# Reworked startup order, three T slots, a longer PE warm-up and a split final unit in the conditional-matrix residual kernel

A Trainium2 kernel in raw Bass, reviewed for correctness before it was run.

## The reference

~~~python
import numpy as np
import jax
import jax.numpy as jnp
def _softmax(x, axis=-1):
    return jax.nn.softmax(x, axis=axis)
def _gelu(x):
    return jax.nn.gelu(x, approximate=True)
def _silu(x):
    return jax.nn.silu(x)
def _sigmoid(x):
    return jax.nn.sigmoid(x)
def _layernorm(x, axis=-1, eps=1e-05):
    m = jnp.mean(x, axis=axis, keepdims=True)
    v = jnp.var(x, axis=axis, keepdims=True)
    return (x - m) / jnp.sqrt(v + eps)
def _scatter_add(tgt, idx, src, axis=0):
    return tgt.at[idx].add(src)
def _segment_sum(src, seg, n):
    return jax.ops.segment_sum(src, seg, n)
kernel_name = 'mk_cond_resid_d1_seqx_r2_a8e0ed'
def setup_inputs(seed: int=0):
    np.random.seed(seed)
    _w = jnp.asarray
    def _rec_inputs():
        import jax
        import jax.numpy as jnp
        _rk = jax.random.key(seed)
        x = -0.0001546 + 1 * jax.random.normal(jax.random.fold_in(_rk, 1), (8, 512, 512), jnp.float32)
        _lenS = 512 - jax.random.randint(jax.random.fold_in(_rk, 7), (8,), 0, max(1, 512 // 4) + 1, jnp.int32)
        _lenS2 = 512 - jax.random.randint(jax.random.fold_in(_rk, 8), (8,), 0, max(1, 512 // 4) + 1, jnp.int32)
        itok_B_1_98 = jax.random.randint(jax.random.fold_in(_rk, 11), (8,), 1, 99, jnp.int32)
        return (x, itok_B_1_98)
    x, itok_B_1_98 = _rec_inputs()
    def _L0_cond_setup():
        import jax, jax.numpy as jnp
        import numpy as np
        B = 128
        D = 512
        K = 100
        key = jax.random.key(seed)
        kx, kt, ks = jax.random.split(key, 3)
        x = jax.random.normal(kx, (B, D, D), dtype=jnp.float32)
        T = jax.random.normal(kt, (K, D, D), dtype=jnp.float32)
        fwd_steps = jax.random.randint(ks, (B,), 1, K + 1, dtype=jnp.int64)
        return {'x': x, 'fwd_steps': fwd_steps, 'T': T}
    _L0_cond_all = _L0_cond_setup()
    _L0_cond_in = {k: v for k, v in _L0_cond_all.items() if k in ('T',)}
    del _L0_cond_all
    return {'x': x, 'itok_B_1_98': itok_B_1_98, 'L0_cond_T': _L0_cond_in['T']}
def reference(x, itok_B_1_98, L0_cond_T):
    import jax
    import jax.numpy as jnp
    def _L0_cond_ref(x, fwd_steps, T):
        import jax, jax.numpy as jnp
        import numpy as np
        B = 128
        D = 512
        K = 100
        Tb = T[fwd_steps - 1]
        return jnp.einsum('bij,bjk->bik', Tb, x)
    x = x + _L0_cond_ref(x, itok_B_1_98, L0_cond_T)
    return x
_drawn_inputs = setup_inputs
def setup_inputs(seed=0):
    import zlib
    import numpy as np
    out = dict(_drawn_inputs(seed))
    spreads = {}
    factors = {}
    for name, (base, spread) in spreads.items():
        noise = np.random.default_rng([zlib.crc32(name.encode()), seed]).standard_normal(out[name].shape)
        drawn = base * np.exp(spread * noise) if base else spread * noise
        out[name] = jnp.asarray(drawn.astype(out[name].dtype))
    for name, factor in factors.items():
        out[name] = (out[name] * factor).astype(out[name].dtype)
    return out
~~~

## The kernel before

This version passed the check below.

~~~python
import concourse.bass as bass
from concourse import mybir
from contextlib import ExitStack
def cond_resid(nc, x, itok, T, out):
    fp32 = mybir.dt.float32
    fp32r = mybir.dt.float32r
    ALU = mybir.AluOpType
    COPY = mybir.ActivationFunctionType.Copy
    B, D, _ = x.shape
    K = T.shape[0]
    P = 128
    N = D // P
    Q = 32
    G = P // Q
    UNITS = B * N
    PAIRS = UNITS // 2
    X_SLOTS, T_SLOTS, X_SETS, T_SETS, OUT_SLOTS = 4, 2, 3, 4, 2
    RADIX = 4096.0
    LEAN = 1.0 - 0.5 / RADIX
    BY_PE = [N] + [1] * (B - 1)
    WARM = 6
    x_part = x.rearrange("b (p u) k -> b p u k", u=N)
    out_part = out.rearrange("b (p u) k -> b p u k", u=N)
    T_rows = T.rearrange("t (p n) j -> t p n j", n=N)
    T_part = T.rearrange("t (m q n) (g c) -> t n g q m c", n=N, q=Q, g=G)
    itok_row = itok.rearrange("(a b) -> a b", a=1)
    ctx = ExitStack()
    with ctx:
        sb = lambda name, shape, dt: ctx.enter_context(nc.sbuf_tensor(name, shape, dt))
        ps = lambda name, shape: ctx.enter_context(nc.psum_tensor(name, shape, fp32))
        sem = lambda name: ctx.enter_context(nc.semaphore(name))
        x_sb = [sb(f"x_sb{s}", [P, N, D], fp32) for s in range(X_SLOTS)]
        T_sb = [sb(f"T_sb{s}", [P, N, D], fp32) for s in range(T_SLOTS)]
        xH = [sb(f"xH{s}", [P, N, D], fp32r) for s in range(X_SETS)]
        xL = [sb(f"xL{s}", [P, N, D], fp32r) for s in range(X_SETS)]
        xD = [sb(f"xD{s}", [P, N, D], fp32r) for s in range(X_SETS)]
        TH_r = [sb(f"TH_r{s}", [P, 2, N, P], fp32r) for s in range(T_SETS)]
        TL = [sb(f"TL{s}", [P, 2, N, P], fp32r) for s in range(T_SETS)]
        TD_r = [sb(f"TD_r{s}", [P, 2, N, P], fp32r) for s in range(T_SETS)]
        out_sb = [sb(f"out_sb{s}", [P, N, D], fp32) for s in range(OUT_SLOTS)]
        eye = sb("eye", [P, P], fp32)
        turned = ps("turned", [P, 2, N, P])
        xH_copy = ps("xH_copy", [P, 2, D])
        same = [ps(f"same{i}", [P, D]) for i in range(2)]
        diff = [ps(f"diff{i}", [P, D]) for i in range(2)]
        eye_step = sem("eye_step")
        x_loaded = [sem(f"x_loaded{s}") for s in range(X_SLOTS)]
        first_x_loaded = [sem(f"first_x_loaded{n}") for n in range(N)]
        T_loaded = [[sem(f"T_loaded{s}_{n}") for n in range(N)] for s in range(T_SLOTS)]
        turned_by_pe = sem("turned_by_pe")
        turned_by_dve = sem("turned_by_dve")
        TH_ready = sem("TH_ready")
        TL_ready = sem("TL_ready")
        TD_ready = sem("TD_ready")
        xH_ready = sem("xH_ready")
        xH_copied = sem("xH_copied")
        first_xL_ready = sem("first_xL_ready")
        xL_ready = sem("xL_ready")
        xD_ready = sem("xD_ready")
        same_ready = sem("same_ready")
        seeded = sem("seeded")
        diff_ready = sem("diff_ready")
        sum_ready = sem("sum_ready")
        stored = [sem(f"stored{s}") for s in range(OUT_SLOTS)]
        last_stored = sem("last_stored")
        block = ctx.enter_context(nc.Block())
        def single_units(k):
            return [2, 3] if k == 0 else []
        def T_pairs(k):
            return [p for p in [k + 2] if p < PAIRS]
        def x_halves(k):
            return [h for h in [k + 2] if h < 2 * B]
        def by_pe(U):
            return U % N < BY_PE[U // N]
        def turns_by_pe(U):
            return sum(by_pe(V) for V in range(U))
        def turns_by_dve(U):
            return U - turns_by_pe(U)
        def wait_turned(eng, U):
            eng.wait_ge(turned_by_pe, turns_by_pe(U))
            if turns_by_dve(U):
                eng.wait_ge(turned_by_dve, turns_by_dve(U))
        def wait_T_loaded(eng, U):
            b, n = U // N, U % N
            s = b % T_SLOTS
            before = sum(1 if by_pe(c * N + n) else G for c in range(s, b + 1, T_SLOTS))
            eng.wait_ge(T_loaded[s][n], 16 * before)
        def half(tiles, h):
            return tiles[h // 2 % X_SETS][:, 2 * (h % 2):2 * (h % 2) + 2]
        def load_x(eng, b, tiles=slice(0, N)):
            eng.dma_start(x_sb[b % X_SLOTS][:, tiles], x_part[b, :, tiles]).then_inc(x_loaded[b % X_SLOTS], 16)
        def load_T(eng, t, b):
            s = b % T_SLOTS
            for n in range(N):
                if by_pe(b * N + n):
                    eng.dma_start(T_sb[s][:, n], T_rows[bass.ds(t, 1), :, n].rearrange("a p j -> (a p) j")
                                  ).then_inc(T_loaded[s][n], 16)
                else:
                    for g in range(G):
                        eng.dma_start(T_sb[s][g * Q:(g + 1) * Q, n].rearrange("q (m c) -> q m c", m=G),
                                      T_part[bass.ds(t, 1), n, g].rearrange("a q m c -> (a q) m c")
                                      ).then_inc(T_loaded[s][n], 16)
        def store(eng, b, tiles, done):
            eng.dma_start(out_part[b, :, tiles], out_sb[b % OUT_SLOTS][:, tiles]).then_inc(done, 16)
        def matrix(eng, b):
            t = eng.value_load(itok_row[0:1, bass.ds(b, 1)]) - 1
            t = t + (t < 0) * K
            t = t * (t > 0)
            t = t + (t > K - 1) * (K - 1 - t)
            return eng.snap(t, min_val=0, max_val=K - 1)
        @block.sync
        def _(sp):
            for b in range(B):
                t = matrix(sp, b)
                if b >= T_SLOTS:
                    wait_turned(sp, (b - T_SLOTS + 1) * N)
                load_T(sp, t, b)
            for n in range(2, N):
                sp.wait_ge(sum_ready, (B - 1) * N + n + 1)
                store(sp, B - 1, slice(n, n + 1), last_stored)
            sp.wait_ge(last_stored, 16 * (N - 1))
            for s in range(OUT_SLOTS):
                sp.wait_ge(stored[s], 16 * ((B - 2 - s) // OUT_SLOTS + 1))
        @block.scalar
        def _(act):
            def cut_first_x(u):
                act.wait_ge(first_x_loaded[u], 16)
                nc.scalar.activation(xH[0][:, u], x_sb[0][:, u], COPY, scale=LEAN).then_inc(xH_ready, 1)
            def cut_x_half(h):
                b = h // 2
                act.wait_ge(x_loaded[b % X_SLOTS], 32 if b == 1 else 16 * ((b - 1) // X_SLOTS + 1) + 16 * (b % X_SLOTS == 1))
                if b >= X_SETS:
                    act.wait_ge(same_ready, (b - X_SETS + 1) * N)
                i = 2 * (h % 2)
                nc.scalar.activation(half(xH, h), x_sb[b % X_SLOTS][:, i:i + 2], COPY, scale=LEAN).then_inc(xH_ready, 2)
            def copy_xH_half(h):
                act.wait_ge(xH_ready, 2 * h + 2)
                if h:
                    act.wait_ge(xD_ready, 2 * h)
                nc.scalar.activation(xH_copy[:], half(xH, h).bitcast(fp32), COPY).then_inc(xH_copied, 2)
            def cut_T(U):
                wait_turned(act, U + 1)
                if U >= 2:
                    act.wait_ge(TL_ready, U - 1)
                nc.scalar.activation(TH_r[U // 2][:, U % 2], turned[:, U % 2], COPY, scale=LEAN / RADIX).then_inc(TH_ready, 1)
            def cut_T_pair(p):
                wait_turned(act, 2 * p + 2)
                if p >= T_SETS:
                    act.wait_ge(same_ready, 2 * (p - T_SETS) + 2)
                    act.wait_ge(TD_ready, 2 * (p - T_SETS) + 2)
                nc.scalar.activation(TH_r[p % T_SETS][:], turned[:], COPY, scale=LEAN / RADIX).then_inc(TH_ready, 2)
            def seed(U):
                act.wait_ge(same_ready, U + 1)
                if U >= 2:
                    act.wait_ge(sum_ready, U - 1)
                nc.scalar.activation(diff[U % 2][:], same[U % 2][:], COPY, scale=-(RADIX + 1.0)).then_inc(seeded, 1)
            for n in range(N):
                act.dma_start(x_sb[0][:, n], x_part[0, :, n]).then_inc(first_x_loaded[n], 16)
            for u in range(N):
                cut_first_x(u)
            cut_T(0)
            for i in (0, 2):
                load_x(act, 1, slice(i, i + 2))
            copy_xH_half(0)
            cut_T(1)
            copy_xH_half(1)
            for k in range(PAIRS):
                b = k // 2
                seed(2 * k)
                for U in single_units(k)[:1]:
                    cut_T(U)
                for h in x_halves(k):
                    if k:
                        cut_x_half(h)
                if k % 2 == 0 and b and b + 2 < B:
                    if b >= 2:
                        act.wait_ge(sum_ready, (b - 1) * N)
                    load_x(act, b + 2)
                for p in T_pairs(k):
                    if k:
                        cut_T_pair(p)
                seed(2 * k + 1)
                if k % 2 == 0 and b:
                    act.wait_ge(sum_ready, b * N)
                    store(act, b - 1, slice(0, N), stored[(b - 1) % OUT_SLOTS])
                for U in single_units(k)[1:]:
                    cut_T(U)
                for h in x_halves(k):
                    if not k:
                        cut_x_half(h)
                    copy_xH_half(h)
                for p in T_pairs(k):
                    if not k:
                        cut_T_pair(p)
                if k == 1:
                    load_x(act, 2)
            act.wait_ge(sum_ready, (B - 1) * N + 2)
            store(act, B - 1, slice(0, 2), last_stored)
        @block.gpsimd
        def _(pool):
            nc.gpsimd.memset(eye[:], 0.0).then_inc(eye_step, 1)
            pool.wait_ge(eye_step, 1)
            nc.gpsimd.affine_select(out=eye[:], in_=eye[:], compare_op=ALU.not_equal, fill=1.0,
                                    base=0, pattern=[[-1, P]], channel_multiplier=1).then_inc(eye_step, 1)
            def cut_x_half(h):
                b, i = h // 2, 2 * (h % 2)
                pool.wait_ge(xH_ready, 2 * h + 2)
                nc.gpsimd.tensor_tensor(half(xL, h), x_sb[b % X_SLOTS][:, i:i + 2], half(xH, h).bitcast(fp32),
                                        ALU.subtract).then_inc(xL_ready, 2)
            def cut_T(U):
                pool.wait_ge(TL_ready, U + 1)
                nc.gpsimd.tensor_tensor(TD_r[U // 2][:, U % 2], TH_r[U // 2][:, U % 2].bitcast(fp32),
                                        TL[U // 2][:, U % 2].bitcast(fp32), ALU.subtract).then_inc(TD_ready, 1)
            def cut_T_pair(p):
                s = p % T_SETS
                pool.wait_ge(TL_ready, 2 * p + 2)
                if p >= T_SETS:
                    pool.wait_ge(diff_ready, 2 * (p - T_SETS) + 2)
                nc.gpsimd.tensor_tensor(TD_r[s][:], TH_r[s][:].bitcast(fp32), TL[s][:].bitcast(fp32), ALU.subtract
                                        ).then_inc(TD_ready, 2)
            cut_T(0)
            cut_T(1)
            for k in range(PAIRS):
                for U in single_units(k):
                    cut_T(U)
                for h in x_halves(k):
                    cut_x_half(h)
                for p in T_pairs(k):
                    cut_T_pair(p)
        @block.vector
        def _(dve):
            def first_xL(u):
                dve.wait_ge(xH_ready, u + 1)
                nc.vector.tensor_tensor(xL[0][:, u], x_sb[0][:, u], xH[0][:, u].bitcast(fp32), ALU.subtract
                                        ).then_inc(first_xL_ready, 1)
            def cut_x_half(h):
                if h < 2:
                    dve.wait_ge(first_xL_ready, 2 * h + 2)
                else:
                    dve.wait_ge(xL_ready, 2 * h - N + 2)
                dve.wait_ge(xH_copied, 2 * h + 2)
                if h // 2 >= X_SETS:
                    dve.wait_ge(diff_ready, (h // 2 - X_SETS + 1) * N)
                nc.vector.scalar_tensor_tensor(half(xD, h), half(xL, h).bitcast(fp32), -RADIX, xH_copy[:],
                                               ALU.mult, ALU.add).then_inc(xD_ready, 2)
            def turn(U):
                b, n = U // N, U % N
                wait_T_loaded(dve, U)
                dve.wait_ge(TL_ready, U - 1)
                nc.vector.transpose(turned[:, U % 2].rearrange("p u (m q) -> p m u q", q=Q),
                                    T_sb[b % T_SLOTS][:, n].rearrange("p (m c u) -> p m u c", c=Q, u=N)
                                    ).then_inc(turned_by_dve, 1)
            def turn_pair(p):
                for U in (2 * p, 2 * p + 1):
                    if not by_pe(U):
                        turn(U)
            def cut_T(U):
                dve.wait_ge(TH_ready, U + 1)
                nc.vector.scalar_tensor_tensor(TL[U // 2][:, U % 2], TH_r[U // 2][:, U % 2].bitcast(fp32), -RADIX,
                                               turned[:, U % 2], ALU.mult, ALU.add).then_inc(TL_ready, 1)
            def cut_T_pair(p):
                s = p % T_SETS
                dve.wait_ge(TH_ready, 2 * p + 2)
                nc.vector.scalar_tensor_tensor(TL[s][:], TH_r[s][:].bitcast(fp32), -RADIX, turned[:],
                                               ALU.mult, ALU.add).then_inc(TL_ready, 2)
            def sum_up(U):
                b, n = U // N, U % N
                dve.wait_ge(diff_ready, U + 1)
                if n == 0 and b >= OUT_SLOTS:
                    dve.wait_ge(stored[b % OUT_SLOTS], 16 * (b // OUT_SLOTS))
                nc.vector.tensor_tensor(out_sb[b % OUT_SLOTS][:, n], x_sb[b % X_SLOTS][:, n], diff[U % 2][:],
                                        ALU.subtract).then_inc(sum_ready, 1)
            for u in range(N):
                first_xL(u)
            cut_T(0)
            cut_x_half(0)
            cut_T(1)
            cut_x_half(1)
            for k in range(PAIRS):
                for p in T_pairs(k):
                    if k:
                        turn_pair(p)
                if k:
                    sum_up(2 * k - 1)
                for U in single_units(k)[:1]:
                    cut_T(U)
                for p in T_pairs(k):
                    if k:
                        cut_T_pair(p)
                sum_up(2 * k)
                for U in single_units(k)[1:]:
                    cut_T(U)
                for h in x_halves(k):
                    cut_x_half(h)
                for p in T_pairs(k):
                    if not k:
                        turn_pair(p)
                        cut_T_pair(p)
            sum_up(UNITS - 1)
        @block.tensor
        def _(pe):
            def warm_up():
                for i in range(2):
                    for j in range(N):
                        nc.tensor.matmul(diff[i][:, j * P:(j + 1) * P], eye[:], eye[:], start=(j == 0), stop=(j == N - 1))
                for _ in range(WARM):
                    nc.tensor.matmul(same[1][:, 0:P], eye[:], eye[:], start=True, stop=True)
            def turn(U):
                s, n = U // N % T_SLOTS, U % N
                wait_T_loaded(pe, U)
                if U >= 2:
                    pe.wait_ge(TL_ready, U - 1)
                rows = T_sb[s][:, n].rearrange("p (c j) -> p j c", j=N)
                for j in range(N):
                    done = nc.tensor.transpose(turned[:, U % 2, j], rows[:, j], eye[:])
                done.then_inc(turned_by_pe, 1)
            def turn_pair(p):
                for U in (2 * p, 2 * p + 1):
                    if by_pe(U):
                        turn(U)
            def multiply_same(U):
                b, n = U // N, U % N
                p, i, s = U // 2 % T_SETS, U % 2, b % X_SETS
                if U >= 2:
                    pe.wait_ge(seeded, U - 1)
                pe.wait_ge(TH_ready, U + 1)
                for j in range(N):
                    if n == 0:
                        pe.wait_ge(xH_ready, b * N + j + 1)
                    nc.tensor.matmul(same[U % 2][:], TH_r[p][:, i, j], xH[s][:, j], start=(j == 0), stop=False)
                pe.wait_ge(TL_ready, U + 1)
                for j in range(N):
                    if n == 0 and b == 0:
                        pe.wait_ge(first_xL_ready, j + 1)
                    elif n == 0:
                        pe.wait_ge(xL_ready, (b - 1) * N + j + 1)
                    done = nc.tensor.matmul(same[U % 2][:], TL[p][:, i, j], xL[s][:, j], start=False, stop=(j == N - 1))
                done.then_inc(same_ready, 1)
            def multiply_diff(U):
                b, n = U // N, U % N
                p, i, s = U // 2 % T_SETS, U % 2, b % X_SETS
                pe.wait_ge(seeded, U + 1)
                pe.wait_ge(TD_ready, U + 1)
                for j in range(N):
                    if n == 0:
                        pe.wait_ge(xD_ready, b * N + j + 1)
                    done = nc.tensor.matmul(diff[U % 2][:], TD_r[p][:, i, j], xD[s][:, j], start=False,
                                            stop=(j == N - 1), skip_group_check=True)
                done.then_inc(diff_ready, 1)
            pe.wait_ge(eye_step, 2)
            warm_up()
            turn(0)
            turn(1)
            for k in range(PAIRS):
                for p in T_pairs(k):
                    if k:
                        turn_pair(p)
                multiply_same(2 * k)
                for U in single_units(k)[:1]:
                    turn(U)
                if k:
                    multiply_diff(2 * k - 1)
                multiply_same(2 * k + 1)
                for U in single_units(k)[1:]:
                    turn(U)
                multiply_diff(2 * k)
                for p in T_pairs(k):
                    if not k:
                        turn_pair(p)
            multiply_diff(UNITS - 1)
def kernel(x, itok_B_1_98, L0_cond_T):
    import numpy as np
    import concourse.bacc as bacc
    from concourse.bass_utils import run_bass_kernel_spmd
    nc = bacc.Bacc("TRN2", target_bir_lowering=False, num_devices=1)
    arrays, args = {}, []
    for name, a in (("x", x), ("itok", itok_B_1_98), ("T", L0_cond_T)):
        arrays[name] = np.ascontiguousarray(a)
        args.append(nc.dram_tensor(name, arrays[name].shape, mybir.dt.from_np(arrays[name].dtype),
                                   kind="ExternalInput").ap())
    out = nc.dram_tensor("out", arrays["x"].shape, mybir.dt.float32, kind="ExternalOutput").ap()
    cond_resid(nc, *args, out)
    return run_bass_kernel_spmd(nc, [arrays], core_ids=[0]).results[0]["out"]
~~~

## The change

The change shortens the head and tail of the pipeline. A third T slot is added, the second batch's matrix is turned wholly on TensorE, x[1] is loaded in four pieces from SP, and the first cuts, turns and xD halves are interleaved more tightly, with extra matmuls to keep the PE warm. The last unit's diff product is computed in two column halves, so that its subtraction and store can begin while the second half is still being multiplied. The arithmetic is meant to be unchanged.

~~~diff
--- before.py
+++ after.py
@@ -13,13 +13,14 @@
     Q = 32
     G = P // Q
     UNITS = B * N
     PAIRS = UNITS // 2
-    X_SLOTS, T_SLOTS, X_SETS, T_SETS, OUT_SLOTS = 4, 2, 3, 4, 2
+    X_SLOTS, T_SLOTS, X_SETS, T_SETS, OUT_SLOTS = 4, 3, 3, 4, 2
     RADIX = 4096.0
     LEAN = 1.0 - 0.5 / RADIX
-    BY_PE = [N] + [1] * (B - 1)
-    WARM = 6
+    BY_PE = [N, N] + [1] * (B - 2)
+    WARM, REWARM = 14, 2
+    HALVES = [slice(0, D // 2), slice(D // 2, D)]
     x_part = x.rearrange("b (p u) k -> b p u k", u=N)
     out_part = out.rearrange("b (p u) k -> b p u k", u=N)
     T_rows = T.rearrange("t (p n) j -> t p n j", n=N)
     T_part = T.rearrange("t (m q n) (g c) -> t n g q m c", n=N, q=Q, g=G)
@@ -59,18 +60,21 @@
         xD_ready = sem("xD_ready")
         same_ready = sem("same_ready")
         seeded = sem("seeded")
         diff_ready = sem("diff_ready")
+        last_diff_ready = sem("last_diff_ready")
         sum_ready = sem("sum_ready")
         stored = [sem(f"stored{s}") for s in range(OUT_SLOTS)]
         last_stored = sem("last_stored")
         block = ctx.enter_context(nc.Block())
         def single_units(k):
             return [2, 3] if k == 0 else []
         def T_pairs(k):
-            return [p for p in [k + 2] if p < PAIRS]
+            return [p for p in {0: [], 1: [2], 2: [3, 4]}.get(k, [k + 2]) if p < PAIRS]
         def x_halves(k):
             return [h for h in [k + 2] if h < 2 * B]
+        def xD_halves(k):
+            return [h for h in [k + 1] if 2 <= h < 2 * B]
         def by_pe(U):
             return U % N < BY_PE[U // N]
         def turns_by_pe(U):
             return sum(by_pe(V) for V in range(U))
@@ -99,10 +103,10 @@
                     for g in range(G):
                         eng.dma_start(T_sb[s][g * Q:(g + 1) * Q, n].rearrange("q (m c) -> q m c", m=G),
                                       T_part[bass.ds(t, 1), n, g].rearrange("a q m c -> (a q) m c")
                                       ).then_inc(T_loaded[s][n], 16)
-        def store(eng, b, tiles, done):
-            eng.dma_start(out_part[b, :, tiles], out_sb[b % OUT_SLOTS][:, tiles]).then_inc(done, 16)
+        def store(eng, b, tiles, done, cols=slice(0, D)):
+            eng.dma_start(out_part[b, :, tiles, cols], out_sb[b % OUT_SLOTS][:, tiles, cols]).then_inc(done, 16)
         def matrix(eng, b):
             t = eng.value_load(itok_row[0:1, bass.ds(b, 1)]) - 1
             t = t + (t < 0) * K
             t = t * (t > 0)
@@ -114,12 +118,16 @@
                 t = matrix(sp, b)
                 if b >= T_SLOTS:
                     wait_turned(sp, (b - T_SLOTS + 1) * N)
                 load_T(sp, t, b)
-            for n in range(2, N):
-                sp.wait_ge(sum_ready, (B - 1) * N + n + 1)
-                store(sp, B - 1, slice(n, n + 1), last_stored)
-            sp.wait_ge(last_stored, 16 * (N - 1))
+                if b == 0:
+                    for n in range(N):
+                        load_x(sp, 1, slice(n, n + 1))
+            sp.wait_ge(sum_ready, UNITS - 1)
+            store(sp, B - 1, slice(N - 2, N - 1), last_stored)
+            sp.wait_ge(sum_ready, UNITS + 1)
+            store(sp, B - 1, slice(N - 1, N), last_stored, HALVES[1])
+            sp.wait_ge(last_stored, 16 * 4)
             for s in range(OUT_SLOTS):
                 sp.wait_ge(stored[s], 16 * ((B - 2 - s) // OUT_SLOTS + 1))
         @block.scalar
         def _(act):
@@ -127,9 +135,9 @@
                 act.wait_ge(first_x_loaded[u], 16)
                 nc.scalar.activation(xH[0][:, u], x_sb[0][:, u], COPY, scale=LEAN).then_inc(xH_ready, 1)
             def cut_x_half(h):
                 b = h // 2
-                act.wait_ge(x_loaded[b % X_SLOTS], 32 if b == 1 else 16 * ((b - 1) // X_SLOTS + 1) + 16 * (b % X_SLOTS == 1))
+                act.wait_ge(x_loaded[b % X_SLOTS], 64 if b == 1 else 16 * ((b - 1) // X_SLOTS + 1) + 48 * (b % X_SLOTS == 1))
                 if b >= X_SETS:
                     act.wait_ge(same_ready, (b - X_SETS + 1) * N)
                 i = 2 * (h % 2)
                 nc.scalar.activation(half(xH, h), x_sb[b % X_SLOTS][:, i:i + 2], COPY, scale=LEAN).then_inc(xH_ready, 2)
@@ -155,48 +163,45 @@
                     act.wait_ge(sum_ready, U - 1)
                 nc.scalar.activation(diff[U % 2][:], same[U % 2][:], COPY, scale=-(RADIX + 1.0)).then_inc(seeded, 1)
             for n in range(N):
                 act.dma_start(x_sb[0][:, n], x_part[0, :, n]).then_inc(first_x_loaded[n], 16)
-            for u in range(N):
-                cut_first_x(u)
+            cut_first_x(0)
+            cut_first_x(1)
+            copy_xH_half(0)
+            cut_first_x(2)
+            cut_first_x(3)
             cut_T(0)
-            for i in (0, 2):
-                load_x(act, 1, slice(i, i + 2))
-            copy_xH_half(0)
+            copy_xH_half(1)
             cut_T(1)
-            copy_xH_half(1)
             for k in range(PAIRS):
                 b = k // 2
                 seed(2 * k)
                 for U in single_units(k)[:1]:
                     cut_T(U)
+                for p in T_pairs(k)[:1]:
+                    cut_T_pair(p)
                 for h in x_halves(k):
-                    if k:
-                        cut_x_half(h)
+                    cut_x_half(h)
                 if k % 2 == 0 and b and b + 2 < B:
                     if b >= 2:
                         act.wait_ge(sum_ready, (b - 1) * N)
                     load_x(act, b + 2)
-                for p in T_pairs(k):
-                    if k:
-                        cut_T_pair(p)
                 seed(2 * k + 1)
+                for U in single_units(k)[1:]:
+                    cut_T(U)
                 if k % 2 == 0 and b:
                     act.wait_ge(sum_ready, b * N)
                     store(act, b - 1, slice(0, N), stored[(b - 1) % OUT_SLOTS])
-                for U in single_units(k)[1:]:
-                    cut_T(U)
                 for h in x_halves(k):
-                    if not k:
-                        cut_x_half(h)
                     copy_xH_half(h)
-                for p in T_pairs(k):
-                    if not k:
-                        cut_T_pair(p)
+                for p in T_pairs(k)[1:]:
+                    cut_T_pair(p)
                 if k == 1:
                     load_x(act, 2)
             act.wait_ge(sum_ready, (B - 1) * N + 2)
             store(act, B - 1, slice(0, 2), last_stored)
+            act.wait_ge(sum_ready, UNITS)
+            store(act, B - 1, slice(N - 1, N), last_stored, HALVES[0])
         @block.gpsimd
         def _(pool):
             nc.gpsimd.memset(eye[:], 0.0).then_inc(eye_step, 1)
             pool.wait_ge(eye_step, 1)
@@ -220,12 +225,14 @@
                                         ).then_inc(TD_ready, 2)
             cut_T(0)
             cut_T(1)
             for k in range(PAIRS):
-                for U in single_units(k):
+                for U in single_units(k)[:1]:
                     cut_T(U)
                 for h in x_halves(k):
                     cut_x_half(h)
+                for U in single_units(k)[1:]:
+                    cut_T(U)
                 for p in T_pairs(k):
                     cut_T_pair(p)
         @block.vector
         def _(dve):
@@ -269,42 +276,44 @@
                 if n == 0 and b >= OUT_SLOTS:
                     dve.wait_ge(stored[b % OUT_SLOTS], 16 * (b // OUT_SLOTS))
                 nc.vector.tensor_tensor(out_sb[b % OUT_SLOTS][:, n], x_sb[b % X_SLOTS][:, n], diff[U % 2][:],
                                         ALU.subtract).then_inc(sum_ready, 1)
-            for u in range(N):
-                first_xL(u)
+            first_xL(0)
+            first_xL(1)
+            cut_x_half(0)
+            first_xL(2)
+            first_xL(3)
             cut_T(0)
-            cut_x_half(0)
+            cut_x_half(1)
             cut_T(1)
-            cut_x_half(1)
             for k in range(PAIRS):
-                for p in T_pairs(k):
-                    if k:
-                        turn_pair(p)
+                for p in T_pairs(k)[:1]:
+                    turn_pair(p)
+                for h in xD_halves(k):
+                    cut_x_half(h)
                 if k:
                     sum_up(2 * k - 1)
-                for U in single_units(k)[:1]:
+                for U in single_units(k):
                     cut_T(U)
-                for p in T_pairs(k):
-                    if k:
-                        cut_T_pair(p)
+                for p in T_pairs(k)[:1]:
+                    cut_T_pair(p)
                 sum_up(2 * k)
-                for U in single_units(k)[1:]:
-                    cut_T(U)
-                for h in x_halves(k):
-                    cut_x_half(h)
-                for p in T_pairs(k):
-                    if not k:
-                        turn_pair(p)
-                        cut_T_pair(p)
-            sum_up(UNITS - 1)
+                for p in T_pairs(k)[1:]:
+                    turn_pair(p)
+                    cut_T_pair(p)
+            for i, cols in enumerate(HALVES):
+                dve.wait_ge(last_diff_ready, i + 1)
+                nc.vector.tensor_tensor(out_sb[(B - 1) % OUT_SLOTS][:, N - 1, cols], x_sb[(B - 1) % X_SLOTS][:, N - 1, cols],
+                                        diff[(UNITS - 1) % 2][:, cols], ALU.subtract).then_inc(sum_ready, 1)
         @block.tensor
         def _(pe):
             def warm_up():
                 for i in range(2):
                     for j in range(N):
                         nc.tensor.matmul(diff[i][:, j * P:(j + 1) * P], eye[:], eye[:], start=(j == 0), stop=(j == N - 1))
-                for _ in range(WARM):
+                rewarm(WARM)
+            def rewarm(times):
+                for _ in range(times):
                     nc.tensor.matmul(same[1][:, 0:P], eye[:], eye[:], start=True, stop=True)
             def turn(U):
                 s, n = U // N % T_SLOTS, U % N
                 wait_T_loaded(pe, U)
@@ -346,29 +355,38 @@
                         pe.wait_ge(xD_ready, b * N + j + 1)
                     done = nc.tensor.matmul(diff[U % 2][:], TD_r[p][:, i, j], xD[s][:, j], start=False,
                                             stop=(j == N - 1), skip_group_check=True)
                 done.then_inc(diff_ready, 1)
+            def multiply_last_diff(U):
+                p, i, s = U // 2 % T_SETS, U % 2, U // N % X_SETS
+                pe.wait_ge(seeded, U + 1)
+                pe.wait_ge(TD_ready, U + 1)
+                for cols in HALVES:
+                    for j in range(N):
+                        done = nc.tensor.matmul(diff[U % 2][:, cols], TD_r[p][:, i, j], xD[s][:, j, cols], start=False,
+                                                stop=(j == N - 1), skip_group_check=True)
+                    done.then_inc(last_diff_ready, 1)
             pe.wait_ge(eye_step, 2)
             warm_up()
             turn(0)
+            rewarm(REWARM)
             turn(1)
+            rewarm(REWARM)
             for k in range(PAIRS):
-                for p in T_pairs(k):
-                    if k:
-                        turn_pair(p)
                 multiply_same(2 * k)
                 for U in single_units(k)[:1]:
                     turn(U)
+                for p in T_pairs(k)[:1]:
+                    turn_pair(p)
                 if k:
                     multiply_diff(2 * k - 1)
                 multiply_same(2 * k + 1)
                 for U in single_units(k)[1:]:
                     turn(U)
                 multiply_diff(2 * k)
-                for p in T_pairs(k):
-                    if not k:
-                        turn_pair(p)
-            multiply_diff(UNITS - 1)
+                for p in T_pairs(k)[1:]:
+                    turn_pair(p)
+            multiply_last_diff(UNITS - 1)
 def kernel(x, itok_B_1_98, L0_cond_T):
     import numpy as np
     import concourse.bacc as bacc
     from concourse.bass_utils import run_bass_kernel_spmd
~~~

## The check

The check is the build for the chip, then a run in the instruction-level simulator with its race detector on. The run must end, and the outputs must be finite and agree with the reference within bounds. The ways it can end:

A. it passes
B. a data race: two accesses to the same memory (SBUF, PSUM or DRAM) that nothing orders, a PSUM bank conflict among them
C. a semaphore race: a wait that different increments can meet, or an increment or clear that is not ordered with a wait and can change what the wait sees
D. deadlock or hang: instructions wait on each other for ever, whether the build finds the cycle, the simulator stops, or the run times out
E. NaN or inf turns up in an output or on the way
F. wrong values: finite, but they differ from the reference by more than the check allows
G. a read of memory that was never written or still holds another tile's data, or an access out of bounds
H. the build refuses the kernel: no space, an operand or instruction that the hardware rules do not allow, or a check of the builder such as low-precision accumulation
I. the chip stops the program with an error

## The review, before the run

**Least trusted place: the tail.** `multiply_last_diff(31)` loops `for cols in HALVES`. It issues four accumulating matmuls into `diff[1][:, 0:256]`, increments `last_diff_ready`, and goes straight on to four more into `diff[1][:, 256:512]`.

VectorE runs `dve.wait_ge(last_diff_ready, i + 1)` and, at value 1, reads `diff[1][:, 0:256]`. Nothing holds the PE's second half until that read ends, and nothing holds the read until the second half ends.

`diff[1]` is `[P, D]` fp32, which is 512 × 4 = 2 KiB, exactly one PSUM bank. The columns are disjoint, but both accesses cover all 128 partitions of that bank. The Trainium skill's PSUM page states that TensorE writing and VectorE reading one bank and quadrant together is a collision even at disjoint columns, and that ordering must be by bank.

The overlap is real in time as well. Four 256-column matmuls follow the increment at once, while the DVE read needs only that increment.

Everywhere else the banks are kept apart:
- `same[0/1]`, `diff[0/1]` and the two halves of `turned` are one bank each.
- Each hand-over is by semaphore: `same_ready`, `seeded`, `diff_ready`, `sum_ready`, `turned_by_pe`, `turned_by_dve`, `TH_ready`, `TL_ready`.
- `xH_copy` is ordered by `xH_copied` and `xD_ready`.

**Deadlock.** Trips 0 to 4 were traced on all engines, then the general trip.
- In trip k, DVE's `cut_x_half(k+1)` needs ACT's `copy_xH_half(k+1)` of trip k-1. That copy needs `xD_ready >= 2(k+1)` and a `sum_ready` reached earlier in DVE's trip k-1.
- `multiply_diff(4b)` needs xD halves 2b and 2b+1, made at DVE trips 2b-1 and 2b, both ahead of `sum_up(4b)`.
- At k=2, pair 3 comes first. Pair 4's `turn(8)` needs `TL_ready >= 7`, which `cut_T_pair(3)` supplies. No cycle was found.

**Coverage.** Units 0–3 come singly. Pair 2 is handled at k=1, pairs 3 and 4 at k=2, and pair k+2 after that up to 15. xD halves 2–15 fall at k=1..14.

**Counts.**
- `x_loaded[1]`: four SP loads give 64. Batch 5 then waits 16·2+48 = 80. ACT passed the 64 before issuing that load.
- `T_loaded` with three slots: for batch 3, n=1, the wait is 16·(1+4) = 80, which matches one row load and then four block loads.
- `sum_ready`: 31 from `sum_up` plus 2 halves is 33. The waits at 30, 31, 32 and 33 match their stores.
- `last_stored`: two SP and two ACT stores give 64.
- `diff_ready` now ends at 31, and no wait asks for 32.

**Reuse.**
- `load_T` waits `(b-2)*N` turns, so all units of batch b-3 have left the slot.
- `xL` reuse is covered by `same_ready` and by ACT's earlier `xD_ready` waits.
- `xD` reuse waits on `diff_ready`.
- `TH_r`, `TL` and `TD_r` keep their `T_SETS` waits.
- `rewarm` writes only `same[1]`, before `multiply_same(1)` restarts that bank on the same engine.

**Space.** SBUF per partition is x 32 + T 24 + xH/xL/xD 72 + TH/TL/TD 48 + out 16 + eye 0.5 = 192.5 KiB, under about 208 KiB usable. PSUM uses all eight banks, as before.

**Numerics.** Warm-up sets the written bits over all of `diff`. The halves use `start=False` on seeded data and cover every column once. Indices `p=3, i=1, s=1` are those the ordinary path would use. The last output row is stored in two disjoint halves.

The only open suspicion is the unordered PE write and DVE read in `diff[1]`'s bank.

A 0.22, B 0.69, C 0.01, D 0.02, E 0.01, F 0.01, G 0.01, H 0.02, I 0.01.

Forecast: B.

## The result

The version failed with a data race.

~~~text
PsumBankConflict: PSUM bank conflict (core 0): DVE READ(diff1) and the earlier PE WRITE(diff1) both use PSUM bank 7, partitions 0-31, and nothing orders them: the earlier instruction is PE instruction #470 and engine DVE is only synchronized with PE instructions through #466. Two engines may not access one 2048-byte PSUM bank within the same 32-partition quadrant at the same time, reads included and whether or not their bytes overlap (here partitions 0-127 on PE and 0-127 on DVE): the bank is one single-ported RAM per partition and the hardware does not arbitrate. On trn2 the NEFF runs to completion and NRT reports TRAINIUM_NC_ERROR_TYPE_PSUM_COLLISION (NRT_EXEC_COMPLETED_WITH_ERR, code 1004), a colliding read can return corrupted data and a colliding Activation or DVE write is mostly dropped; measured for every pairing of a PE write, an Activation read or write and a DVE read or write in one block, clean across quadrants and across banks. Order the two with a semaphore wait, or put them on different banks. (neuron-cc's scheduler fences such pairs, in a pass concourse does not run; Tile serializes the accesses to each PSUM bank.)
Prior Instruction I-2083 :  PE Matmult out=[dt.float32@diff1_set+256:[[512, 128], [1, 256]]] in=[dt.float32r@xD1_set+1792:[[2048, 128], [1, 256]], dt.float32r@TD_r3_set+896:[[1024, 128], [1, 128]]] start_tensor_calc=False stop_tensor_calc=True tile_size=(128, 128) tile_position=(0, 0)  update:S[last_diff_ready]++1
Current Instruction I-1328 : DVE TensorTensor wait:S[last_diff_ready]>=1 out=[dt.float32@out_sb1_set+1536:[[2048, 128], [1, 256]]] in=[dt.float32@x_sb3_set+1536:[[2048, 128], [1, 256]], dt.float32@diff1_set:[[512, 128], [1, 256]]] op=AluOpType.subtract  update:S[sum_ready]++1
~~~

## The repair

A later version passed the same check. Against the failing version:

~~~diff
--- before.py
+++ after.py
@@ -44,6 +44,7 @@
         xH_copy = ps("xH_copy", [P, 2, D])
         same = [ps(f"same{i}", [P, D]) for i in range(2)]
         diff = [ps(f"diff{i}", [P, D]) for i in range(2)]
+        last_diff = [diff[(UNITS - 1) % 2], same[UNITS % 2]]
         eye_step = sem("eye_step")
         x_loaded = [sem(f"x_loaded{s}") for s in range(X_SLOTS)]
         first_x_loaded = [sem(f"first_x_loaded{n}") for n in range(N)]
@@ -161,7 +162,12 @@
                 act.wait_ge(same_ready, U + 1)
                 if U >= 2:
                     act.wait_ge(sum_ready, U - 1)
-                nc.scalar.activation(diff[U % 2][:], same[U % 2][:], COPY, scale=-(RADIX + 1.0)).then_inc(seeded, 1)
+                if U < UNITS - 1:
+                    nc.scalar.activation(diff[U % 2][:], same[U % 2][:], COPY, scale=-(RADIX + 1.0)).then_inc(seeded, 1)
+                    return
+                act.wait_ge(seeded, U)
+                for bank, cols in zip(last_diff, HALVES):
+                    nc.scalar.activation(bank[:, cols], same[U % 2][:, cols], COPY, scale=-(RADIX + 1.0)).then_inc(seeded, 1)
             for n in range(N):
                 act.dma_start(x_sb[0][:, n], x_part[0, :, n]).then_inc(first_x_loaded[n], 16)
             cut_first_x(0)
@@ -303,7 +309,7 @@
             for i, cols in enumerate(HALVES):
                 dve.wait_ge(last_diff_ready, i + 1)
                 nc.vector.tensor_tensor(out_sb[(B - 1) % OUT_SLOTS][:, N - 1, cols], x_sb[(B - 1) % X_SLOTS][:, N - 1, cols],
-                                        diff[(UNITS - 1) % 2][:, cols], ALU.subtract).then_inc(sum_ready, 1)
+                                        last_diff[i][:, cols], ALU.subtract).then_inc(sum_ready, 1)
         @block.tensor
         def _(pe):
             def warm_up():
@@ -358,11 +364,11 @@
                 done.then_inc(diff_ready, 1)
             def multiply_last_diff(U):
                 p, i, s = U // 2 % T_SETS, U % 2, U // N % X_SETS
-                pe.wait_ge(seeded, U + 1)
+                pe.wait_ge(seeded, U + 2)
                 pe.wait_ge(TD_ready, U + 1)
-                for cols in HALVES:
+                for bank, cols in zip(last_diff, HALVES):
                     for j in range(N):
-                        done = nc.tensor.matmul(diff[U % 2][:, cols], TD_r[p][:, i, j], xD[s][:, j, cols], start=False,
+                        done = nc.tensor.matmul(bank[:, cols], TD_r[p][:, i, j], xD[s][:, j, cols], start=False,
                                                 stop=(j == N - 1), skip_group_check=True)
                     done.then_inc(last_diff_ready, 1)
             pe.wait_ge(eye_step, 2)
~~~

## Which parts matter

Each of these was run through the same check:

- only the part of the repair at lines 47 to 47 (from `eye_step = sem("eye_step")`) of the failing version: failed with a data race, as before
- the repair without its part at lines 164 to 164 (from `nc.scalar.activation(diff[U % 2][:], same[U % 2][:], COPY, scale=-(RAD`) of the failing version: deadlocked ("DeadlockException: Deadlock detected! / simulate(): machine quiescent with 7 timeline(s) still parked — deadlock: /   core 0 I-1017: parked on SemWait { wait: SyncWait { sync_type: semaphore, id: 135, ant_name: Some("sum_ready"), wait_mode: sem_ge_imm, wait_value: Some(32), wait_reg: None }, receive_overhead_ns: 4 }")
- the repair without its part at lines 306 to 306 (from `diff[(UNITS - 1) % 2][:, cols], ALU.subtract).then_inc(sum_ready, 1)`) of the failing version: gave wrong values ("output 0 (8, 512, 512): relative error 1.761e-01 (under 2e-2 is asked for); farthest at (7, 187, 463): 49.58083724975586 for -95.81705474853516")
- the repair without its part at lines 361 to 365 (from `pe.wait_ge(seeded, U + 1)`) of the failing version: failed with a data race, as before

## Why

**Fault.** The new tail splits the last product into column halves that share one PSUM bank. In `multiply_last_diff(31)` the loop `for cols in HALVES` writes `diff[U % 2][:, cols]`. Here U % 2 = 1, so both halves lie in `diff[1]`. That tensor is `[P, D]` fp32, 512 × 4 = 2048 bytes per partition, exactly one bank.

**Order of events.**
- The PE issues four matmuls into columns 0–255, and the fourth increments `last_diff_ready` to 1. With no wait it issues four more into columns 256–511.
- VectorE's first subtraction waits `dve.wait_ge(last_diff_ready, i + 1)` with i = 0. It may therefore start at value 1 and reads `diff[1][:, 0:256]`.
- The second four matmuls and that read share a bank and all 128 partitions, and no semaphore orders them.

**The message fits.** The PE write is `diff1_set+256` from `xD1_set+1792`, and 3 × 512 + 256 = 1792. Its weights are `TD_r3_set+896`, and 4 × 128 + 3 × 128 = 896. That is j = 3 of the second half. VectorE is synchronized through PE #466 and the conflict is with #470, four instructions later. Four is the number of matmuls in the second half.

**The repair.** `last_diff = [diff[(UNITS - 1) % 2], same[UNITS % 2]]` gives `diff[1]` to the first half and `same[0]` to the second. The VectorE read and the concurrent PE writes then use different banks. This removes the sharing of a bank, not the overlap in time, and the early start of the first subtraction is kept.

`same[0]` is free by then. Its last product was unit 30, and `seed(30)` read it. The new `act.wait_ge(seeded, U)` waits for 31, so that read has completed before ScalarE overwrites the bank. Unit 30's matmuls wrote every column of `same[0]`, so `start=False` still adds onto the seed.

**The parts that were run.**
- The line 47 part alone still races. It only defines a list that nothing uses.
- Without the change at 361–365, the race remains, because both halves still go to `diff[1]`. This part holds the bank move on the PE side.
- Without the change at 306, the values are wrong and no race is reported. VectorE's second half reads `diff[1][:, 256:512]`, which the repair no longer seeds for unit 31 and which still holds unit 29. The farthest point agrees: batch 7, row 187 = 46 × 4 + 3 gives n = 3, and column 463 is in the second half.
- Without the change at 164, it deadlocks. In PE order, `multiply_last_diff(31)` comes last and waits `seeded` ≥ 33. In ScalarE order, `seed(31)` has already run and brought `seeded` to 32, and nothing later increments it. `last_diff_ready` then stays 0, VectorE adds no more to `sum_ready`, and it stays at 31. The parked wait for `sum_ready` 32 matches ScalarE's final `act.wait_ge(sum_ready, UNITS)`. It is a consequence, not the start.

So the PE, ScalarE and VectorE parts belong together, and the list is what they name.

**Not involved.** The new start-up order, the third T slot, the four-piece load of x[1] and the longer warm-up are unchanged in the version that passes.

**Not settled.** The value 33 in the PE wait, and `act.wait_ge(seeded, U)`, were not tested apart from their neighbouring lines. A smaller repair would make VectorE wait for `last_diff_ready` 2 before its first read, which gives up the overlap of that read with the second half (not run).

## On a chip

Yes, if the two accesses overlap in time. The Trainium skill's PSUM page says that a TensorE write and a VectorE read in one bank and quadrant raise `PSUM_COLLISION`, even at disjoint columns, that the run ends with status 1004, and that colliding reads mostly return wrong data. How often they would overlap in this kernel on a chip is not shown.

## The review in hindsight

The forecast was right, and so was the place. The deciding step was to size the tensor rather than the slices: "512 × 4 = 2 KiB, exactly one PSUM bank", followed by "The columns are disjoint, but both accesses cover all 128 partitions of that bank."

The review had already looked for ordering in both directions and found none, because the PE continues past the increment and VectorE needs only value 1. The message names the same pair of accesses.

The count and deadlock checks are not contradicted either: the repaired version keeps the lines they cite and passes. No step in the review is contradicted by the runs.

## What to carry to other kernels

When one accumulation is split by columns so that a reader can start early, check which PSUM banks the pieces occupy. Disjoint columns of one bank still conflict if the writer goes on while another engine reads the same quadrant.

Either put each piece in its own bank, with that bank's earlier accesses ordered before it, or make the reader wait for the last write. When a piece moves to another bank, move its seed, its matmuls and its read together, recount the semaphore, and check that the new bank's written bits are set wherever a nonzero seed must be added to. Here, leaving out the matmuls with their wait, the read, or the seed gave the old race, wrong values and a deadlock, in that order.
